# A change to a kernel

A Trainium2 kernel in raw Bass. Each change is traced through the code before it is run; then its result is given, and at the end why.

## The inputs

From the reference program:

~~~python
kernel_name = 'mk_adj_preln_d2_adj_512_702b9b'
_drawn_inputs = setup_inputs
def setup_inputs(seed: int = 0):
    np.random.seed(seed)
    _w = jnp.asarray
    def _rec_inputs():
        import jax
        import jax.numpy as jnp
        _gk = jax.random.key(seed)
        x = -0.0002928 + 1 * jax.random.normal(jax.random.fold_in(_gk, 1), (4096, 512), jnp.float32)
        _w = (1.0 + jnp.arange(4096, dtype=jnp.float32)) ** -0.5
        _w = _w / _w.mean()
        _pij = jnp.clip(0.00195312 * _w[:, None] * _w[None, :], 0.0, 1.0)
        _a = jax.random.uniform(jax.random.fold_in(_gk, 2), (4096, 4096)) < _pij
        _af = _a.astype(jnp.float32)
        adj = _af
        return x, adj
    x, adj = _rec_inputs()
    def _L0_gnn_setup():
        import jax, jax.numpy as jnp
        import numpy as np
        N = 8192
        D_IN = 512
        D_OUT = 512
        NEG_BIG = -9000000000000000.0
        key = jax.random.key(seed)
        kx, ka, kw, kb, kn, ke = jax.random.split(key, 6)
        x = jax.random.normal(kx, (N, D_IN), dtype=jnp.float32)
        adj = (jax.random.uniform(ka, (N, N)) > 0.9).astype(jnp.float32)
        stdv = 1.0 / np.sqrt(D_OUT)
        weight = jax.random.uniform(kw, (D_IN, D_OUT), minval=-stdv, maxval=stdv, dtype=jnp.float32)
        bias = jax.random.uniform(kb, (D_OUT,), minval=-stdv, maxval=stdv, dtype=jnp.float32)
        node_w = jax.random.uniform(kn, (D_IN, 1), minval=-1.0, maxval=1.0, dtype=jnp.float32)
        stdv_e = 1.0 / np.sqrt(D_IN)
        edge_w = jax.random.uniform(ke, (D_IN, D_IN), minval=-stdv_e, maxval=stdv_e, dtype=jnp.float32)
        return {'x': x, 'adj': adj, 'weight': weight, 'bias': bias, 'node_w': node_w, 'edge_w': edge_w}
    _L0_gnn_all = _L0_gnn_setup()
    _L0_gnn_in = {k: v for k, v in _L0_gnn_all.items() if k in ('weight', 'bias', 'node_w', 'edge_w', )}
    del _L0_gnn_all
    def _L1_gnn_setup():
        import jax, jax.numpy as jnp
        import numpy as np
        key = jax.random.key(seed)
        k1, k2, k3 = jax.random.split(key, 3)
        N, D_in, D_out = (8192, 512, 512)
        features = jax.random.normal(k1, (N, D_in), dtype=jnp.float32)
        adj = jax.random.uniform(k2, (N, N), dtype=jnp.float32)
        limit = float(np.sqrt(6.0 / (D_in + D_out)))
        weight = jax.random.uniform(k3, (D_in, D_out), dtype=jnp.float32, minval=-limit, maxval=limit)
        return {'features': features, 'adj': adj, 'weight': weight}
    _L1_gnn_all = _L1_gnn_setup()
    _L1_gnn_in = {k: v for k, v in _L1_gnn_all.items() if k in ('weight', )}
    del _L1_gnn_all
    return {
        "x": x,
        "adj": adj,
        "L0_gnn_weight": _L0_gnn_in["weight"],
        "L0_gnn_bias": _L0_gnn_in["bias"],
        "L0_gnn_node_w": _L0_gnn_in["node_w"],
        "L0_gnn_edge_w": _L0_gnn_in["edge_w"],
        "L1_gnn_weight": _L1_gnn_in["weight"],
    }
def setup_inputs(seed=0):
    import zlib
    import numpy as np
    out = dict(_drawn_inputs(seed))
    spreads = {}
    factors = {'L0_gnn_weight': 29.767, 'L0_gnn_node_w': 28.863, 'L0_gnn_edge_w': 35.327}
    for name, (base, spread) in spreads.items():
        noise = np.random.default_rng([zlib.crc32(name.encode()), seed]).standard_normal(out[name].shape)
        drawn = base * np.exp(spread * noise) if base else spread * noise
        out[name] = jnp.asarray(drawn.astype(out[name].dtype))
    for name, factor in factors.items():
        out[name] = (out[name] * factor).astype(out[name].dtype)
    return out
~~~

## The kernel

This version passes the check below. Parts that the changes do not touch are left out, as marked.

~~~python
from contextlib import ExitStack
import concourse.bass as bass
from concourse import mybir
import numpy as np
P = 128
N, D = 4096, 512
TILES = N // P
KD = D // P
CW = 512
CHUNKS = N // CW
BPC = CW // P
GT = 4
GROUPS = TILES // GT
EPS = 1e-5
NEG_BIG = -9000000000000000.0
H_SCALE = 64.0
W_SCALE = 64.0
G_SCALE = 8.0
S_SCALE = 16.0
P_SCALE = 256.0
Y_SCALE = 64.0
E_SCALE = G_SCALE * G_SCALE
AHEAD = 2
SUPER = CW // P
SUPERS = TILES // SUPER
class Row:
    def __init__(self, R, s, par):
        self.R, self.s, self.par = R, s, par
        self.tile = s * 2 + (SUPER * R + par)
        self.last = isinstance(s, int) and self.tile == TILES - 1
        computed, moved = CHUNKS - R, CHUNKS - 1 - R
        self.computed0 = s * (2 * computed) + (sum(SUPER * (CHUNKS - r) for r in range(R)) + par * computed)
        self.moved0 = s * (2 * moved) + (sum(SUPER * (CHUNKS - 1 - r) for r in range(R)) + par * moved)
        self.moved_half = s * moved + sum(SUPER // 2 * (CHUNKS - 1 - r) for r in range(R))
        self.loaded_half = s * R + sum(SUPER // 2 * r for r in range(R))
    def score_bank(self, c):
        return (self.par * (CHUNKS - self.R) + c - self.R) % 2
    def moved_slot(self, c):
        return (self.par * (CHUNKS - 1 - self.R) + c - self.R - 1) % 2
    def moved_uses(self, c):
        return self.moved_half + (self.par * (CHUNKS - 1 - self.R) + c - self.R - 1) // 2
    def loaded_slot(self, c):
        return (self.par * self.R + c) % 2
    def loaded_uses(self, c):
        return self.loaded_half + (self.par * self.R + c) // 2
def wait_from(engine, semaphore, value):
    if isinstance(value, int) and value <= 0:
        return
    engine.wait_ge(semaphore, value)
def build_program(nc, x, adj, weight, bias, node_w, edge_w, weight1, out):
    f32, f16 = mybir.dt.float32, mybir.dt.float16
    ALU, ACT, AX = mybir.AluOpType, mybir.ActivationFunctionType, mybir.AxisListType
    adjT_dram = nc.dram_tensor("adjT_scratch", (TILES, P, N), f16, kind="Internal").ap()
    y_dram = nc.dram_tensor("y_scratch", (TILES, P, 2, D), f16, kind="Internal").ap()
    scores_dram = nc.dram_tensor("scores_scratch", (TILES, P, N), f32, kind="Internal").ap()
    x1_dram = nc.dram_tensor("x1_scratch", (TILES, P, D), f32, kind="Internal").ap()
    x_groups = x.rearrange("(g t p) d -> g p t d", t=GT, p=P)
    x_tiles = x.rearrange("(t p) d -> t p d", p=P)
    adj_tiles = adj.rearrange("(t p) n -> t p n", p=P)
    out_tiles = out.rearrange("(t p) d -> t p d", p=P)
    with ExitStack() as ctx:
        def sb(name, shape, dt):
            return ctx.enter_context(nc.sbuf_tensor(name, shape, dt))
        def sem(name):
            return ctx.enter_context(nc.semaphore(name))
        gT_hi = sb("gT_hi", [P, KD, N], f16)
        gT_lo = sb("gT_lo", [P, KD, N], f16)
        s_hi = sb("s_hi", [P, TILES, D], f16)
        s_lo = sb("s_lo", [P, TILES, D], f16)
        probs = sb("probs", [P, N], f32)
        adj_sb = sb("adj_sb", [P, 2, N], f32)
        w1_hl = sb("w1_hl", [P, 2, KD, D], f16)
        shared = sb("shared", [P, 8192], f16)
# ... lines 74 to 83 left out
        ones = sb("ones", [P, P], f32)
# ... lines 85 to 101 left out
        row_max = sb("row_max", [P, 1], f32)
        neg_max = sb("neg_max", [P, 1], f32)
        chunk_sum = sb("chunk_sum", [P, 2, CHUNKS], f32)
        row_sum = sb("row_sum", [P, 1], f32)
        row_rec = sb("row_rec", [P, 1], f32)
        row_fac = sb("row_fac", [P, 1], f32)
        edge_hl = shared[:, 0:4096].rearrange("p (h k n) -> p h k n", h=2, k=KD)
        w_hl = shared[:, 4096:8192].rearrange("p (h k n) -> p h k n", h=2, k=KD)
        hT = probs[:, :].bitcast(f16).rearrange("p (s h k n) -> p s h k n", s=2, h=2, k=KD)
        xg = adj_sb[:, 0, :].rearrange("p (s t d) -> p s t d", s=2, t=GT)
        hg = adj_sb[:, 1, :].rearrange("p (s t d) -> p s t d", s=2, t=GT)
        stage_edge = s_lo[:, 24:32, :].rearrange("p a b -> p (a b)").bitcast(f32)
        stage_w = s_hi[:, 24:32, :].rearrange("p a b -> p (a b)").bitcast(f32)
        stage_w1 = s_hi[:, 16:24, :].rearrange("p a b -> p (a b)").bitcast(f32)
        penalty = shared[:, 0:1024].bitcast(mybir.dt.bfloat16).rearrange("p (s n) -> p s n", s=2)
        adj_16 = shared[:, 1024:2048].rearrange("p (s n) -> p s n", s=2)
# ... lines 118 to 121 left out
        y_hi = gT_hi[:, :, :].rearrange("p k n -> p (k n)").rearrange("p (j d) -> p j d", d=D)
        y_lo = gT_lo[:, :, :].rearrange("p k n -> p (k n)").rearrange("p (j d) -> p j d", d=D)
        adjT_grp = [adj_sb[:, :, :].rearrange("p s n -> p (s n)").bitcast(f16).rearrange("p (t n) -> p t n", t=GT),
                    s_hi[:, :, :].rearrange("p j d -> p (j d)").rearrange("p (t n) -> p t n", t=GT)]
        x1_grp = probs[:, :].rearrange("p (s t d) -> p s t d", s=2, t=GT)
        out_grp = s_lo[:, :, :].rearrange("p j d -> p (j d)").bitcast(f32).rearrange(
            "p (s t d) -> p s t d", s=4, t=GT)
        banks = ctx.enter_context(nc.psum_tensor("banks", [P, 8, 512], f32))
        hT_ps = [banks[:, b, :] for b in (0, 1)]
        g_ps = [banks[:, b, :] for b in (2, 3)]
        s_ps = [banks[:, b, :] for b in (4, 5)]
        node_ps = banks[:, 6, :]
        score_ps = [banks[:, b, :] for b in (0, 1)]
        pT_ps = [banks[:, b, :] for b in (2, 3)]
# ... lines 136 to 172 left out
        penalty_made = sem("penalty_made")
        score_done = sem("score_done")
        masked = sem("masked")
# ... lines 176 to 187 left out
        adj_16_made = sem("adj_16_made")
# ... lines 189 to 200 left out
        y_lo_made = sem("y_lo_made")
        y_stored = sem("y_stored")
        Y_LOADS = [(0, 16), (16, 28), (28, 31), (31, 32)]
        y_in = [sem(f"y_in{n}") for n in range(len(Y_LOADS))]
        adjT_in = [sem("adjT_in0"), sem("adjT_in1")]
        x1_in = [sem("x1_in0"), sem("x1_in1")]
        z_done = sem("z_done")
        relu_made = sem("relu_made")
        out_made = sem("out_made")
        out_stored = [sem("out_stored0"), sem("out_stored1")]
        block = ctx.enter_context(nc.Block())
        def steps(engine, step, unroll_last=False):
            for par in range(2):
                step(par, Row(0, 0, par))
            for par in range(2):
                step(2 + par, Row(0, 1, par))
            for R in range(1, SUPERS):
                if unroll_last and R == SUPERS - 1:
                    for s in range(SUPER // 2):
                        for par in range(2):
                            row = Row(R, s, par)
                            step(row.tile, row)
                else:
                    with engine.Fori(0, SUPER // 2) as s:
                        for par in range(2):
                            row = Row(R, s, par)
                            step(row.tile, row)
        def parts(i, row):
            if isinstance(i, int):
                return row is not None, 1 <= i <= TILES, i >= 2
            return True, True, True
        @block.sync
        def _(sp):
# ... lines 234 to 250 left out
            def load_adj(i, slot, hf):
                cols = slice(hf * N // 2, (hf + 1) * N // 2)
                sp.dma_start(adj_sb[:, slot, cols], adj_tiles[bass.ds(i, 1), :, cols].rearrange("o p n -> (o p) n")
                             ).then_inc(adj_in[slot][hf], 16)
            def load_x(i):
                sp.dma_start(x_sb[:, :], x_tiles[bass.ds(i, 1)].rearrange("o p d -> (o p) d")).then_inc(x_in, 16)
# ... lines 257 to 260 left out
            def load_scores(row, c):
                i = row.tile
                sp.wait_ge(masked, i * CHUNKS + (c - 1 if c >= 2 else 0))
                sp.dma_start(loaded[:, row.loaded_slot(c), :],
                             scores_dram[bass.ds(i, 1), :, c * CW:(c + 1) * CW].rearrange("o p n -> (o p) n")
                             ).then_inc(loaded_in[row.loaded_slot(c)], 16)
            def store_scoresT(row, c):
                slot = row.moved_slot(c)
                sp.wait_ge(scoresT_made, row.moved0 + c - row.R)
                sp.dma_start(scores_dram[c * BPC:(c + 1) * BPC, :, bass.ds(row.tile * P, P)].rearrange("b p n -> p b n"),
                             scoresT_sb[:, slot]).then_inc(scoresT_out[slot], 16)
            def store_y(y):
                sp.wait_ge(y_lo_made, y + 1)
                sp.dma_start(y_dram[bass.ds(y, 1)].rearrange("o p h d -> (o p) h d"), y_out[:, :, :]).then_inc(y_stored, 16)
            def step(i, row=None):
                scores, products, layer1 = parts(i, row)
                R = row.R if row else 0
                if scores and R:
                    for sl in range(2):
                        sp.wait_ge(scoresT_out[sl], 16 * sum(SUPER // 2 * (CHUNKS - 1 - r) for r in range(R)))
                    for c in range(min(R, 2)):
                        load_scores(row, c)
                if layer1:
                    sp.wait_ge(x1_made, i - 1)
                    sp.dma_start(x1_dram[bass.ds(i - 2, 1)].rearrange("o p d -> (o p) d"), x_sb[:, :]).then_inc(x1_out, 16)
                if scores and not products:
                    sp.wait_ge(hT_done, GROUPS * KD)
                    load_adj(1, 1, 0)
                    load_adj(1, 1, 1)
                for c in range(2, CHUNKS):
                    if scores and products and not row.last and c in (4, 7):
                        sp.wait_ge(probs_made, i * CHUNKS - (4 if c == 4 else 0))
                        load_adj(i + 1, 1 - row.par, 0 if c == 4 else 1)
                    if scores and c < R:
                        load_scores(row, c)
                    if scores and c > R + 1:
                        store_scoresT(row, c - 1)
                    if layer1 and products and c == 5:
                        sp.wait_ge(x1_out, (i - 1) * 16)
                        sp.wait_ge(h1_made, i - 1)
                        load_x(i - 1)
                if scores and R < CHUNKS - 1:
                    store_scoresT(row, CHUNKS - 1)
                if layer1:
                    store_y(i - 2)
            steps(sp, step, unroll_last=True)
            def load_y(n):
                a, b = Y_LOADS[n]
                for hl, to in ((0, y_hi), (1, y_lo)):
                    sp.dma_start(to[:, a:b, :], y_dram[a:b, :, hl, :].rearrange("j p d -> p j d")).then_inc(y_in[n], 16)
            def load_adjT(G, slot):
                sp.dma_start(adjT_grp[slot], adjT_dram[bass.ds(G * GT, GT)].rearrange("t p n -> p t n")).then_inc(adjT_in[slot], 16)
            def load_x1(G, slot):
                sp.dma_start(x1_grp[:, slot], x1_dram[bass.ds(G * GT, GT)].rearrange("t p d -> p t d")).then_inc(x1_in[slot], 16)
# ... lines 315 to 335 left out
            def group(G, slot, ahead):
                if ahead:
                    sp.wait_ge(z_done, G * GT + GT)
                    load_adjT(G + 2, slot)
                for t in range(GT):
                    sp.wait_ge(out_made, G * GT + t + 1)
                    sp.dma_start(out_tiles[bass.ds(G * GT + t, 1)].rearrange("o p d -> (o p) d"),
                                 out_grp[:, slot, t]).then_inc(out_stored[slot], 16)
                if ahead:
                    load_x1(G + 2, slot)
            with sp.Fori(0, GROUPS // 2 - 1) as s:
                group(s * 2, 0, True)
                group(s * 2 + 1, 1, True)
            group(GROUPS - 2, 0, False)
            group(GROUPS - 1, 1, False)
            for sl in range(2):
                sp.wait_ge(out_stored[sl], GROUPS // 2 * GT * 16)
        @block.gpsimd
        def _(pool):
            nc.gpsimd.memset(ident[:, :], 0.0).then_inc(ident_made, 1)
            pool.wait_ge(ident_made, 1)
            nc.gpsimd.affine_select(out=ident[:, :], in_=ident[:, :], compare_op=ALU.not_equal, fill=1.0,
                                    base=0, pattern=[[-1, P]], channel_multiplier=1).then_inc(ident_made, 1)
            pool.wait_ge(ident_made, 2)
            nc.gpsimd.tensor_copy(ident_16[:, :], ident[:, :]).then_inc(ident_made, 1)
            nc.gpsimd.memset(half[:, :], -0.5).then_inc(ones_made, 1)
            nc.gpsimd.memset(ones[:, :], 1.0).then_inc(ones_made, 1)
            pool.wait_ge(ones_made, 2)
            with pool.Fori(0, GROUPS) as g:
                pool.wait_ge(var_made, g + 1)
                nc.gpsimd.tensor_tensor(rough[:, :], var_eps[:, :], half[:, :], ALU.pow).then_inc(rough_made, 1)
            pool.wait_ge(bias_in, 16)
            def copy_g(i):
                for hl, src in ((0, gT_hi), (1, gT_lo)):
                    nc.gpsimd.tensor_copy(g_cur[:, hl], src[:, :, bass.ds(i * P, P)]).then_inc(g_cur_made, 1)
            pool.wait_ge(g_lo_made, GROUPS * KD)
            pool.wait_ge(g_hi_made, GROUPS * KD)
            copy_g(0)
            def cast_adj(i, par, chunks):
                for c in chunks:
                    if c % 4 == 0:
                        pool.wait_ge(adj_in[par][c // 4], (i - par) * 8 + 16)
                    wait_from(pool, adjT_done, i * CHUNKS + c - 1)
                    nc.gpsimd.tensor_tensor(adj_16[:, c % 2], adj_sb[:, par, c * CW:(c + 1) * CW],
                                            ones[:, 0:1].to_broadcast((P, CW)), ALU.mult).then_inc(adj_16_made, 1)
            pool.wait_ge(node_done, GROUPS)
            cast_adj(0, 0, [0])
            def step(i, row=None):
                scores, products, layer1 = parts(i, row)
                par = row.par if row else 0
                if scores:
                    cast_adj(i, par, range(1, 4))
                if layer1:
                    pool.wait_ge(var_made, i - 1 + GROUPS)
                    nc.gpsimd.tensor_tensor(rough[:, 0:1], var_eps[:, 0:1], half[:, 0:1], ALU.pow).then_inc(rough_made, 1)
                if scores:
                    cast_adj(i, par, range(4, CHUNKS))
                if products:
                    pool.wait_ge(x_in, i * 16)
                    nc.gpsimd.tensor_tensor(x_sb[:, :], x_sb[:, :], bias_sb[:, :], ALU.add).then_inc(xb_made, 1)
                if scores and not row.last:
                    cast_adj(i + 1, 1 - par, [0])
                    pool.wait_ge(score_done, row.computed0 + CHUNKS - row.R)
                    copy_g(i + 1)
            steps(pool, step, unroll_last=True)
            step(TILES)
            step(TILES + 1)
        @block.scalar
        def _(act):
            def hi_of_weight(to, src, arrived):
                act.wait_ge(arrived, 16)
                nc.scalar.activation(to, src, ACT.Copy, scale=W_SCALE).then_inc(w_hi_made, 1)
# ... lines 408 to 410 left out
            def hT_hi(g, k, slot):
                act.wait_ge(hT_done, g * KD + k + 1)
                wait_from(act, node_done, g - 1)
                nc.scalar.activation(hT[:, slot, 0, k], hT_ps[k % 2], ACT.Relu).then_inc(hT_hi_made, 1)
# ... lines 415 to 433 left out
            def exp_chunk(c, par):
                piece = probs[:, c * CW:(c + 1) * CW]
                nc.scalar.activation(piece, piece, ACT.Exp, bias=neg_max[:, :], scale=1.0 / E_SCALE,
                                     accum_out=chunk_sum[:, par, c:c + 1]).then_inc(exp_made, 1)
            def copy_scoresT(row, c):
                act.wait_ge(scoresT_done, row.moved0 + c - row.R)
                slot = row.moved_slot(c)
                wait_from(act, scoresT_out[slot], row.moved_uses(c) * 16)
                nc.scalar.activation(scoresT_sb[:, slot].rearrange("p b n -> p (b n)"), scoresT_ps,
                                     ACT.Copy).then_inc(scoresT_made, 1)
            def store_adjT(i, pair):
                act.wait_ge(adjT_made, i * CHUNKS + 2 * pair + 2)
                act.dma_start(adjT_dram[bass.ds(i, 1), :, pair * 1024:(pair + 1) * 1024].rearrange("o p n -> (o p) n"),
                              adjT_sb[:, pair % 2, :]).then_inc(adjT_out[pair % 2], 16)
            def step(i, row=None):
                scores, products, layer1 = parts(i, row)
                par = row.par if row else 0
                first = isinstance(i, int) and i == 0
                for c in range(CHUNKS):
                    if scores and c in (2, 4, 6):
                        store_adjT(i, c // 2 - 1)
                    if products:
                        n = (i - 1) * CHUNKS + c
                        act.wait_ge(pT_done, n + 1)
                        wait_from(act, att_done, n - 1)
                        nc.scalar.activation(pT_hi[:, c % 2].rearrange("p b n -> p (b n)"), pT_ps[c % 2], ACT.Copy,
                                             scale=P_SCALE).then_inc(pT_hi_made, 1)
                        if c + AHEAD < CHUNKS:
                            exp_chunk(c + AHEAD, 1 - par)
                    if scores and c > row.R:
                        act.wait_ge(masked, i * CHUNKS + c + 1)
                        wait_from(act, scoresT_done, row.moved0 + c - row.R - 2)
                        nc.scalar.activation(raw[:, row.moved_slot(c), :], score_ps[row.score_bank(c)],
                                             ACT.Copy).then_inc(raw_made, 1)
                    if scores and c > row.R + 1:
                        copy_scoresT(row, c - 1)
                    if scores:
                        act.wait_ge(adjT_done, i * CHUNKS + c + 1)
                        if c % 2 == 0:
                            wait_from(act, adjT_out[(c // 2) % 2], (i * 2 + c // 4) * 16)
                        nc.scalar.activation(adjT_sb[:, (c // 2) % 2, (c % 2) * CW:(c % 2 + 1) * CW], adjT_ps,
                                             ACT.Copy).then_inc(adjT_made, 1)
                    if layer1 and c == 6:
                        act.wait_ge(h1T_done, i - 1)
                        nc.scalar.activation(h1T[:, 0].rearrange("p k n -> p (k n)"), h1T_ps, ACT.Relu).then_inc(h1T_hi_made, 1)
                    if first and c == 4:
                        act.wait_ge(node_step, 3)
                        nc.scalar.activation(node_att[:, :], logits[:, :], ACT.Exp, bias=node_neg[:, :],
                                             accum_out=node_sum[:, :]).then_inc(node_exp_made, 1)
                if scores:
                    store_adjT(i, CHUNKS // 2 - 1)
                    act.wait_ge(max_step, i * 2 + 2)
                    for c in range(AHEAD):
                        exp_chunk(c, par)
                    if row.R < CHUNKS - 1:
                        copy_scoresT(row, CHUNKS - 1)
                if layer1:
                    act.wait_ge(y_done, i - 1)
                    wait_from(act, y_stored, (i - 2) * 16)
                    nc.scalar.activation(y_out[:, 0], y_ps, ACT.Copy,
                                         scale=Y_SCALE / (H_SCALE * W_SCALE)).then_inc(y_hi_made, 1)
# ... lines 495 to 497 left out
            def group(G, slot):
                for t in range(GT):
                    act.wait_ge(z_done, G * GT + t + 1)
                    nc.scalar.activation(out_grp[:, slot, t], banks[:, slot * GT + t, :], ACT.Relu,
                                         scale=1.0 / Y_SCALE).then_inc(relu_made, 1)
            group(0, 0)
            group(1, 1)
            with act.Fori(1, GROUPS // 2) as s:
                for slot in range(2):
                    act.wait_ge(out_stored[slot], s * GT * 16)
                    group(s * 2 + slot, slot)
        @block.vector
        def _(dve):
            def lo_of(to, src, scale, hi, made):
                nc.vector.scalar_tensor_tensor(out=to, in0=src, scalar=scale, in1=hi,
                                               op0=ALU.mult, op1=ALU.subtract).then_inc(made, 1)
            def newton_step(n, width):
                nc.vector.tensor_tensor(newton[:, 0:width], rough[:, 0:width], rough[:, 0:width], ALU.mult).then_inc(stats_made, 1)
                dve.wait_ge(stats_made, n + 1)
                nc.vector.tensor_tensor(newton[:, 0:width], newton[:, 0:width], var_eps[:, 0:width], ALU.mult).then_inc(stats_made, 1)
                dve.wait_ge(stats_made, n + 2)
                nc.vector.tensor_scalar(newton[:, 0:width], newton[:, 0:width], -0.5 * H_SCALE, 1.5 * H_SCALE,
                                        ALU.mult, ALU.add).then_inc(stats_made, 1)
                dve.wait_ge(stats_made, n + 3)
                nc.vector.tensor_tensor(rstd[:, 0:width], newton[:, 0:width], rough[:, 0:width], ALU.mult).then_inc(stats_made, 1)
                dve.wait_ge(stats_made, n + 4)
            GROUP_STATS = GT + 1 + 4
            def gather_stats(g, slot):
                for t in range(GT):
                    nc.vector.bn_stats(stats[:, t, :], xg[:, slot, t]).then_inc(stats_made, 1)
# ... lines 528 to 539 left out
            def hT_lo(g, k, slot):
                dve.wait_ge(hT_hi_made, g * KD + k + 1)
                nc.vector.scalar_tensor_tensor(out=hT[:, slot, 1, k], in0=hT_ps[k % 2], scalar=0.0, in1=hT[:, slot, 0, k],
                                               op0=ALU.max, op1=ALU.subtract).then_inc(hT_lo_made, 1)
# ... lines 544 to 593 left out
            project(GROUPS - 1, 1, False, None)
            dve.wait_ge(logits_made, GROUPS)
            nc.vector.tensor_reduce(out=node_col[:, :], in_=logits[:, :], axis=AX.X, op=ALU.max).then_inc(node_step, 1)
            dve.wait_ge(node_step, 1)
            nc.vector.tensor_scalar(node_row[:, :], ones[:, :], node_col[:, :], None, ALU.mult).then_inc(node_step, 1)
            def make_penalty(i, c, par):
                if c % 4 == 0:
                    dve.wait_ge(adj_in[par][c // 4], (i - par) * 8 + 16)
                wait_from(dve, masked, i * CHUNKS + c - 1)
                nc.vector.tensor_scalar(penalty[:, c % 2], adj_sb[:, par, c * CW:(c + 1) * CW], 0.0,
                                        NEG_BIG * E_SCALE, ALU.is_le, ALU.mult).then_inc(penalty_made, 1)
            def times_adj(i, c, par):
                dve.wait_ge(exp_made, i * CHUNKS + c + 1)
                piece = probs[:, c * CW:(c + 1) * CW]
                nc.vector.tensor_tensor(piece, piece, adj_sb[:, par, c * CW:(c + 1) * CW], ALU.mult).then_inc(probs_made, 1)
            def wait_for_scores(i, row, c):
                if c < row.R:
                    dve.wait_ge(loaded_in[row.loaded_slot(c)], row.loaded_uses(c) * 16 + 16)
                    dve.wait_ge(pT_done, (i - 1) * CHUNKS + c + 1)
                else:
                    dve.wait_ge(score_done, row.computed0 + c - row.R + 1)
                dve.wait_ge(penalty_made, i * CHUNKS + c + 1)
            STATS0 = GROUPS * GROUP_STATS
            TILE_STATS = 2 + 4
            def step(i, row=None):
                scores, products, layer1 = parts(i, row)
                par = row.par if row else 0
                first = isinstance(i, int) and i == 0
                if scores:
                    make_penalty(i, 0, par)
                for c in range(CHUNKS):
                    if layer1 and c == 1:
                        dve.wait_ge(stats_made, STATS0 + (i - 2) * TILE_STATS + 1)
                    if scores and c == CHUNKS - 1:
                        wait_for_scores(i, row, c)
                    if products:
                        dve.wait_ge(pT_hi_made, (i - 1) * CHUNKS + c + 1)
# ... lines 631 to 638 left out
                        make_penalty(i, c + 1, par)
                    if scores:
                        source = loaded[:, row.loaded_slot(c), :] if c < row.R else score_ps[row.score_bank(c)]
                        nc.vector.tensor_tensor_reduce(probs[:, c * CW:(c + 1) * CW], source, penalty[:, c % 2],
                                                       1.0, -3.0e38, ALU.add, ALU.max,
                                                       chunk_max[:, c:c + 1]).then_inc(masked, 1)
                    if layer1 and c == 0:
                        dve.wait_ge(x1_made, i - 1)
                        nc.vector.bn_stats(stats[:, 0, :], x_sb[:, :]).then_inc(stats_made, 1)
                    if layer1 and c == 1:
                        base = STATS0 + (i - 2) * TILE_STATS
                        dve.wait_ge(stats_made, base + 2)
                        nc.vector.tensor_scalar(var_eps[:, 0:1], moments[:, 0, 1:2], EPS, None, ALU.add).then_inc(var_made, 1)
                    if layer1 and c == 3:
                        base = STATS0 + (i - 2) * TILE_STATS
                        dve.wait_ge(rough_made, i - 1 + GROUPS)
                        newton_step(base + 2, 1)
                        wait_from(dve, h1T_done, i - 2)
                        nc.vector.tensor_scalar(h1_sb[:, :], x_sb[:, :], moments[:, 0, 0:1], rstd[:, 0:1],
                                                ALU.subtract, ALU.mult).then_inc(h1_made, 1)
                    if layer1 and c == 6:
                        dve.wait_ge(h1T_hi_made, i - 1)
                        nc.vector.scalar_tensor_tensor(out=h1T[:, 1].rearrange("p k n -> p (k n)"), in0=h1T_ps, scalar=0.0,
                                                       in1=h1T[:, 0].rearrange("p k n -> p (k n)"),
                                                       op0=ALU.max, op1=ALU.subtract).then_inc(h1T_lo_made, 1)
                    if first and c == 2:
                        dve.wait_ge(node_row_done, 1)
                        nc.vector.tensor_reduce(out=node_neg[:, :], in_=y_ps[:, 0:P], axis=AX.X, op=ALU.max,
                                                negate=True).then_inc(node_step, 1)
                    if first and c == 6:
                        dve.wait_ge(node_total_done, 1)
                        nc.vector.reciprocal(node_rec[:, :], y_ps[:, 0:1]).then_inc(node_step, 1)
                        dve.wait_ge(node_step, 4)
                        nc.vector.tensor_scalar(node_att[:, :], node_att[:, :], node_rec[:, :], 1.0 / (P_SCALE * S_SCALE),
                                                ALU.mult, ALU.mult).then_inc(node_step, 1)
                if scores:
                    dve.wait_ge(masked, i * CHUNKS + CHUNKS)
                    nc.vector.tensor_reduce(out=row_max[:, :], in_=chunk_max[:, :], axis=AX.X, op=ALU.max).then_inc(max_step, 1)
                    dve.wait_ge(max_step, i * 2 + 1)
                    nc.vector.tensor_scalar(neg_max[:, :], row_max[:, :], -1.0 / E_SCALE, None, ALU.mult).then_inc(max_step, 1)
                    for c in range(AHEAD):
                        times_adj(i, c, par)
                if layer1:
                    dve.wait_ge(y_hi_made, i - 1)
                    lo_of(y_out[:, 1], y_ps, Y_SCALE / (H_SCALE * W_SCALE), y_out[:, 0], y_lo_made)
                if products:
                    base = (i - 1) * 3
                    if isinstance(i, int) and i == 1:
                        dve.wait_ge(node_step, 5)
                    nc.vector.reduce_sum(out=row_sum[:, :], in_=chunk_sum[:, 1 - par, :], axis=AX.X).then_inc(sum_step, 1)
                    dve.wait_ge(sum_step, base + 1)
                    nc.vector.reciprocal(row_rec[:, :], row_sum[:, :]).then_inc(sum_step, 1)
                    dve.wait_ge(sum_step, base + 2)
                    nc.vector.tensor_tensor(row_fac[:, :], row_rec[:, :], node_att[:, bass.ds(i - 1, 1)], ALU.mult).then_inc(sum_step, 1)
                    dve.wait_ge(sum_step, base + 3)
                    dve.wait_ge(xb_made, i)
                    dve.wait_ge(att_done, i * CHUNKS)
                    nc.vector.scalar_tensor_tensor(out=x_sb[:, :], in0=att_ps, scalar=row_fac[:, :], in1=x_sb[:, :],
                                                   op0=ALU.mult, op1=ALU.add).then_inc(x1_made, 1)
            steps(dve, step)
            step(TILES)
            step(TILES + 1)
            with dve.Fori(0, GROUPS // 2) as s:
                for slot in range(2):
                    dve.wait_ge(x1_in[slot], s * 16 + 16)
                    for t in range(GT):
                        dve.wait_ge(relu_made, (s * 2 + slot) * GT + t + 1)
                        nc.vector.tensor_tensor(out_grp[:, slot, t], out_grp[:, slot, t], x1_grp[:, slot, t],
                                                ALU.add).then_inc(out_made, 1)
        @block.tensor
        def _(pe):
            def product(bank, stationary, moving, done):
                for k in range(KD):
                    for n, (a, b) in enumerate(((0, 0), (0, 1), (1, 0))):
                        last = nc.tensor.matmul(bank, stationary(a, k), moving(b, k), start=(k == 0 and n == 0),
                                                stop=(k == KD - 1 and n == 2))
                last.then_inc(done, 1)
            def transposed(bank, block_of, done, identity=ident):
                for b in range(BPC):
                    last = nc.tensor.transpose(bank[:, b * P:(b + 1) * P], block_of(b), identity[:, :])
                last.then_inc(done, 1)
            def transpose_h(g, k, slot):
                pe.wait_ge(h_made, g * GT + GT)
                wait_from(pe, hT_lo_made, g * KD + k - 1)
                transposed(hT_ps[k % 2], lambda t: hg[:, slot, t, k * P:(k + 1) * P], hT_done)
# ... lines 724 to 753 left out
            def transpose_scores(row, c):
                m = row.moved0 + c - row.R - 1
                pe.wait_ge(raw_made, m + 1)
                wait_from(pe, scoresT_made, m)
                transposed(scoresT_ps, lambda b: raw[:, row.moved_slot(c), b * P:(b + 1) * P], scoresT_done)
            def add_products(i, c):
                n = (i - 1) * CHUNKS + c
                pe.wait_ge(pT_lo_made, n + 1)
                if c == 0:
                    wait_from(pe, x1_made, i - 1)
                for b in range(BPC):
                    j = c * BPC + b
                    for m, (pT, s) in enumerate(((pT_hi, s_hi), (pT_hi, s_lo), (pT_lo, s_hi))):
                        last = nc.tensor.matmul(att_ps, pT[:, c % 2, b, :], s[:, j, :], start=(j == 0 and m == 0),
                                                stop=(j == TILES - 1 and m == 2))
                last.then_inc(att_done, 1)
            def step(i, row=None):
                scores, products, layer1 = parts(i, row)
                par = row.par if row else 0
                first = isinstance(i, int) and i == 0
                for c in range(CHUNKS):
                    if products:
                        n = (i - 1) * CHUNKS + c
                        pe.wait_ge(probs_made, n + 1)
                        wait_from(pe, pT_lo_made, n - 1)
                        transposed(pT_ps[c % 2], lambda b: probs[:, c * CW + b * P:c * CW + (b + 1) * P], pT_done)
                    if scores and c >= row.R:
                        k = c - row.R
                        if k == 0:
                            pe.wait_ge(g_cur_made, i * 2 + 2)
                        wait_from(pe, masked, i * CHUNKS + (c - 1 if k >= 2 else 0))
                        wait_from(pe, raw_made, row.moved0 + (k - 2 if k >= 2 else 0))
                        product(score_ps[row.score_bank(c)], lambda a, k: g_cur[:, a, k, :],
                                lambda b, k: (gT_hi, gT_lo)[b][:, k, c * CW:(c + 1) * CW], score_done)
                        if k >= 2:
                            transpose_scores(row, c - 1)
                    if scores:
                        pe.wait_ge(adj_16_made, i * CHUNKS + c + 1)
                        wait_from(pe, adjT_made, i * CHUNKS + c)
                        transposed(adjT_ps, lambda b: adj_16[:, c % 2, b * P:(b + 1) * P], adjT_done, ident_16)
                    if layer1 and c == 5:
                        pe.wait_ge(h1_made, i - 1)
                        wait_from(pe, y_lo_made, i - 2)
                        transposed(h1T_ps, lambda k: h1_sb[:, k * P:(k + 1) * P], h1T_done)
                    if layer1 and c == 7:
                        pe.wait_ge(h1T_lo_made, i - 1)
                        product(y_ps, lambda a, k: h1T[:, a, k, :], lambda b, k: w1_hl[:, b, k, :], y_done)
                    if first and c == 0:
                        pe.wait_ge(node_step, 2)
                        nc.tensor.matmul(y_ps[:, 0:P], node_row[:, :], ident[:, :], start=True, stop=True).then_inc(node_row_done, 1)
                    if first and c == 5:
                        pe.wait_ge(node_exp_made, 1)
                        nc.tensor.matmul(y_ps[:, 0:1], ones[:, :], node_sum[:, :], start=True, stop=True).then_inc(node_total_done, 1)
                    if products and c >= 1:
                        add_products(i, c - 1)
                if scores and row.R < CHUNKS - 1:
                    transpose_scores(row, CHUNKS - 1)
                if products:
                    add_products(i, CHUNKS - 1)
# ... lines 813 to 816 left out
            def group(G, slot, first=False):
                for j in range(TILES):
                    if first:
                        for n, (a, b) in enumerate(Y_LOADS):
                            if j == a:
                                pe.wait_ge(y_in[n], 32)
                    for t in range(GT):
                        for m, y in enumerate((y_hi, y_lo)):
                            last = nc.tensor.matmul(banks[:, slot * GT + t, :], adjT_grp[slot][:, t, j * P:(j + 1) * P],
                                                    y[:, j, :], start=(j == 0 and m == 0), stop=(j == TILES - 1 and m == 1))
                        if j == TILES - 1:
                            last.then_inc(z_done, 1)
            pe.wait_ge(adjT_in[0], 16)
            group(0, 0, first=True)
            pe.wait_ge(adjT_in[1], 16)
            group(1, 1)
            with pe.Fori(1, GROUPS // 2) as s:
                for slot in range(2):
                    pe.wait_ge(adjT_in[slot], s * 16 + 16)
                    pe.wait_ge(relu_made, (s * 2 + slot - 1) * GT)
                    group(s * 2 + slot, slot)
_INS = ["x", "adj", "L0_gnn_weight", "L0_gnn_bias", "L0_gnn_node_w", "L0_gnn_edge_w", "L1_gnn_weight"]
def kernel(**inputs):
    import concourse.bacc as bacc
    from concourse.bass_utils import run_bass_kernel_spmd
    nc = bacc.Bacc("TRN2", target_bir_lowering=False, num_devices=1, dynamic_dma_scratch_size=1024)
    arrays, args = {}, []
    for name in _INS:
        a = np.ascontiguousarray(inputs[name])
        arrays[f"in_{name}"] = a
        args.append(nc.dram_tensor(f"in_{name}", a.shape, mybir.dt.from_np(a.dtype), kind="ExternalInput").ap())
    out = nc.dram_tensor("out", (N, D), mybir.dt.float32, kind="ExternalOutput").ap()
    build_program(nc, *args, out)
    results = run_bass_kernel_spmd(nc, [arrays], core_ids=[0])
    return results.results[0]["out"]
~~~

## The check

Each version is built for the chip and then run in the instruction-level simulator with its race detector on. The run must end, and the outputs must be finite and agree with the reference within bounds. A version can fail by a data race, a semaphore race, a deadlock, NaN or inf, wrong values, a read of memory that it has not written, or a refusal by the build. The simulator fills memory that was never written with NaN and refuses most reads of bytes that still belong to an earlier tile.

## Change 1, to the kernel above

~~~diff
--- before.py
+++ after.py
@@ -105,6 +105,10 @@
         row_sum = sb("row_sum", [P, 1], f32)
         row_rec = sb("row_rec", [P, 1], f32)
         row_fac = sb("row_fac", [P, 1], f32)
+        odd_chunk = sb("odd_chunk", [P, CHUNKS], f32)
+        odd_tile = sb("odd_tile", [P, TILES], f32)
+        odd_row = sb("odd_row", [P, 1], f32)
+        odd_count = sb("odd_count", [P, 1], mybir.dt.int32)
         edge_hl = shared[:, 0:4096].rearrange("p (h k n) -> p h k n", h=2, k=KD)
         w_hl = shared[:, 4096:8192].rearrange("p (h k n) -> p h k n", h=2, k=KD)
         hT = probs[:, :].bitcast(f16).rearrange("p (s h k n) -> p s h k n", s=2, h=2, k=KD)
@@ -126,6 +130,11 @@
         x1_grp = probs[:, :].rearrange("p (s t d) -> p s t d", s=2, t=GT)
         out_grp = s_lo[:, :, :].rearrange("p j d -> p (j d)").bitcast(f32).rearrange(
             "p (s t d) -> p s t d", s=4, t=GT)
+        exact_adj = adj_sb[:, 0, :]
+        exact_adjT = adj_sb[:, 1, :]
+        exact_y = [s_hi[:, :, :].rearrange("p j d -> p (j d)").bitcast(f32).rearrange("p (j d) -> p j d", d=D),
+                   s_lo[:, :, :].rearrange("p j d -> p (j d)").bitcast(f32).rearrange("p (j d) -> p j d", d=D)]
+        exact_x1, exact_out = probs[:, 0:D], probs[:, D:2 * D]
         banks = ctx.enter_context(nc.psum_tensor("banks", [P, 8, 512], f32))
         hT_ps = [banks[:, b, :] for b in (0, 1)]
         g_ps = [banks[:, b, :] for b in (2, 3)]
@@ -208,6 +217,20 @@
         relu_made = sem("relu_made")
         out_made = sem("out_made")
         out_stored = [sem("out_stored0"), sem("out_stored1")]
+        odd_made = sem("odd_made")
+        odd_tile_made = sem("odd_tile_made")
+        odd_row_made = sem("odd_row_made")
+        odd_total_done = sem("odd_total_done")
+        odd_count_made = sem("odd_count_made")
+        exact_y_made = sem("exact_y_made")
+        exact_adj_in = sem("exact_adj_in")
+        exact_x1_in = sem("exact_x1_in")
+        exact_adjT_done = sem("exact_adjT_done")
+        exact_adjT_made = sem("exact_adjT_made")
+        exact_z_done = sem("exact_z_done")
+        exact_relu_made = sem("exact_relu_made")
+        exact_out_made = sem("exact_out_made")
+        exact_stored = sem("exact_stored")
         block = ctx.enter_context(nc.Block())
         def steps(engine, step, unroll_last=False):
             for par in range(2):
@@ -350,6 +373,18 @@
             group(GROUPS - 1, 1, False)
             for sl in range(2):
                 sp.wait_ge(out_stored[sl], GROUPS // 2 * GT * 16)
+            sp.wait_ge(odd_count_made, 1)
+            with sp.If(sp.value_load(odd_count[0:1, 0:1]) > 0):
+                with sp.Fori(0, TILES) as i:
+                    sp.wait_ge(exact_adjT_done, i * CHUNKS)
+                    sp.dma_start(exact_adj, adj_tiles[bass.ds(i, 1)].rearrange("o p n -> (o p) n")).then_inc(exact_adj_in, 16)
+                    sp.wait_ge(exact_stored, i * 16)
+                    sp.dma_start(exact_x1, x1_dram[bass.ds(i, 1)].rearrange("o p d -> (o p) d")).then_inc(exact_x1_in, 16)
+                    sp.wait_ge(exact_out_made, i + 1)
+                    sp.dma_start(out_tiles[bass.ds(i, 1)].rearrange("o p d -> (o p) d"), exact_out).then_inc(exact_stored, 16)
+                sp.wait_ge(exact_stored, TILES * 16)
+            with sp.Else():
+                sp.wait_ge(odd_count_made, 1)
         @block.gpsimd
         def _(pool):
             nc.gpsimd.memset(ident[:, :], 0.0).then_inc(ident_made, 1)
@@ -376,6 +411,7 @@
                     if c % 4 == 0:
                         pool.wait_ge(adj_in[par][c // 4], (i - par) * 8 + 16)
                     wait_from(pool, adjT_done, i * CHUNKS + c - 1)
+                    wait_from(pool, odd_made, i * CHUNKS + c - 1)
                     nc.gpsimd.tensor_tensor(adj_16[:, c % 2], adj_sb[:, par, c * CW:(c + 1) * CW],
                                             ones[:, 0:1].to_broadcast((P, CW)), ALU.mult).then_inc(adj_16_made, 1)
             pool.wait_ge(node_done, GROUPS)
@@ -506,6 +542,20 @@
                 for slot in range(2):
                     act.wait_ge(out_stored[slot], s * GT * 16)
                     group(s * 2 + slot, slot)
+            act.wait_ge(odd_count_made, 1)
+            with act.If(act.value_load(odd_count[0:1, 0:1]) > 0):
+                with act.Fori(0, TILES) as i:
+                    for c in range(CHUNKS):
+                        if c == 0:
+                            act.wait_ge(exact_z_done, i)
+                        act.wait_ge(exact_adjT_done, i * CHUNKS + c + 1)
+                        nc.scalar.activation(exact_adjT[:, c * CW:(c + 1) * CW], banks[:, c % 2, :],
+                                             ACT.Copy).then_inc(exact_adjT_made, 1)
+                    act.wait_ge(exact_z_done, i + 1)
+                    act.wait_ge(exact_stored, i * 16)
+                    nc.scalar.activation(exact_out, banks[:, 2, :], ACT.Relu, scale=1.0 / Y_SCALE).then_inc(exact_relu_made, 1)
+            with act.Else():
+                act.wait_ge(odd_count_made, 1)
         @block.vector
         def _(dve):
             def lo_of(to, src, scale, hi, made):
@@ -599,7 +649,7 @@
             def make_penalty(i, c, par):
                 if c % 4 == 0:
                     dve.wait_ge(adj_in[par][c // 4], (i - par) * 8 + 16)
-                wait_from(dve, masked, i * CHUNKS + c - 1)
+                wait_from(dve, odd_made, i * CHUNKS + c - 1)
                 nc.vector.tensor_scalar(penalty[:, c % 2], adj_sb[:, par, c * CW:(c + 1) * CW], 0.0,
                                         NEG_BIG * E_SCALE, ALU.is_le, ALU.mult).then_inc(penalty_made, 1)
             def times_adj(i, c, par):
@@ -613,14 +663,24 @@
                 else:
                     dve.wait_ge(score_done, row.computed0 + c - row.R + 1)
                 dve.wait_ge(penalty_made, i * CHUNKS + c + 1)
+            def compare_adj(i, c, par):
+                dve.wait_ge(adj_16_made, i * CHUNKS + c + 1)
+                dve.wait_ge(masked, i * CHUNKS + c + 1)
+                nc.vector.scalar_tensor_tensor(out=penalty[:, c % 2], in0=adj_sb[:, par, c * CW:(c + 1) * CW], scalar=1.0,
+                                               in1=adj_16[:, c % 2], op0=ALU.mult, op1=ALU.not_equal,
+                                               accum_out=odd_chunk[:, c:c + 1]).then_inc(odd_made, 1)
             STATS0 = GROUPS * GROUP_STATS
             TILE_STATS = 2 + 4
             def step(i, row=None):
                 scores, products, layer1 = parts(i, row)
                 par = row.par if row else 0
                 first = isinstance(i, int) and i == 0
+                last = isinstance(i, int) and i == TILES
                 if scores:
                     make_penalty(i, 0, par)
+                if last:
+                    dve.wait_ge(odd_tile_made, TILES)
+                    nc.vector.tensor_reduce(out=odd_row[:, :], in_=odd_tile[:, :], axis=AX.X, op=ALU.add).then_inc(odd_row_made, 1)
                 for c in range(CHUNKS):
                     if layer1 and c == 1:
                         dve.wait_ge(stats_made, STATS0 + (i - 2) * TILE_STATS + 1)
@@ -642,6 +702,7 @@
                         nc.vector.tensor_tensor_reduce(probs[:, c * CW:(c + 1) * CW], source, penalty[:, c % 2],
                                                        1.0, -3.0e38, ALU.add, ALU.max,
                                                        chunk_max[:, c:c + 1]).then_inc(masked, 1)
+                        compare_adj(i, c, par)
                     if layer1 and c == 0:
                         dve.wait_ge(x1_made, i - 1)
                         nc.vector.bn_stats(stats[:, 0, :], x_sb[:, :]).then_inc(stats_made, 1)
@@ -665,6 +726,9 @@
                         dve.wait_ge(node_row_done, 1)
                         nc.vector.tensor_reduce(out=node_neg[:, :], in_=y_ps[:, 0:P], axis=AX.X, op=ALU.max,
                                                 negate=True).then_inc(node_step, 1)
+                    if last and c == 3:
+                        dve.wait_ge(odd_total_done, 1)
+                        nc.vector.tensor_scalar(odd_count[:, :], y_ps[:, 0:1], 1.0, None, ALU.mult).then_inc(odd_count_made, 1)
                     if first and c == 6:
                         dve.wait_ge(node_total_done, 1)
                         nc.vector.reciprocal(node_rec[:, :], y_ps[:, 0:1]).then_inc(node_step, 1)
@@ -678,6 +742,9 @@
                     nc.vector.tensor_scalar(neg_max[:, :], row_max[:, :], -1.0 / E_SCALE, None, ALU.mult).then_inc(max_step, 1)
                     for c in range(AHEAD):
                         times_adj(i, c, par)
+                    dve.wait_ge(odd_made, i * CHUNKS + CHUNKS)
+                    nc.vector.tensor_reduce(out=odd_tile[:, bass.ds(i, 1)], in_=odd_chunk[:, :], axis=AX.X,
+                                            op=ALU.add).then_inc(odd_tile_made, 1)
                 if layer1:
                     dve.wait_ge(y_hi_made, i - 1)
                     lo_of(y_out[:, 1], y_ps, Y_SCALE / (H_SCALE * W_SCALE), y_out[:, 0], y_lo_made)
@@ -705,6 +772,20 @@
                         dve.wait_ge(relu_made, (s * 2 + slot) * GT + t + 1)
                         nc.vector.tensor_tensor(out_grp[:, slot, t], out_grp[:, slot, t], x1_grp[:, slot, t],
                                                 ALU.add).then_inc(out_made, 1)
+            dve.wait_ge(odd_count_made, 1)
+            with dve.If(dve.value_load(odd_count[0:1, 0:1]) > 0):
+                dve.wait_ge(z_done, TILES)
+                for sl in range(2):
+                    dve.wait_ge(out_stored[sl], GROUPS // 2 * GT * 16)
+                for h in range(2):
+                    rows = slice(h * TILES // 2, (h + 1) * TILES // 2)
+                    nc.vector.tensor_tensor(exact_y[h], y_hi[:, rows, :], y_lo[:, rows, :], ALU.add).then_inc(exact_y_made, 1)
+                with dve.Fori(0, TILES) as i:
+                    dve.wait_ge(exact_x1_in, i * 16 + 16)
+                    dve.wait_ge(exact_relu_made, i + 1)
+                    nc.vector.tensor_tensor(exact_out, exact_out, exact_x1, ALU.add).then_inc(exact_out_made, 1)
+            with dve.Else():
+                dve.wait_ge(odd_count_made, 1)
         @block.tensor
         def _(pe):
             def product(bank, stationary, moving, done):
@@ -771,6 +852,7 @@
                 scores, products, layer1 = parts(i, row)
                 par = row.par if row else 0
                 first = isinstance(i, int) and i == 0
+                last = isinstance(i, int) and i == TILES
                 for c in range(CHUNKS):
                     if products:
                         n = (i - 1) * CHUNKS + c
@@ -794,6 +876,8 @@
                     if layer1 and c == 5:
                         pe.wait_ge(h1_made, i - 1)
                         wait_from(pe, y_lo_made, i - 2)
+                        if last:
+                            pe.wait_ge(odd_count_made, 1)
                         transposed(h1T_ps, lambda k: h1_sb[:, k * P:(k + 1) * P], h1T_done)
                     if layer1 and c == 7:
                         pe.wait_ge(h1T_lo_made, i - 1)
@@ -801,6 +885,10 @@
                     if first and c == 0:
                         pe.wait_ge(node_step, 2)
                         nc.tensor.matmul(y_ps[:, 0:P], node_row[:, :], ident[:, :], start=True, stop=True).then_inc(node_row_done, 1)
+                    if last and c == 2:
+                        pe.wait_ge(odd_row_made, 1)
+                        pe.wait_ge(y_lo_made, i - 2)
+                        nc.tensor.matmul(y_ps[:, 0:1], ones[:, :], odd_row[:, :], start=True, stop=True).then_inc(odd_total_done, 1)
                     if first and c == 5:
                         pe.wait_ge(node_exp_made, 1)
                         nc.tensor.matmul(y_ps[:, 0:1], ones[:, :], node_sum[:, :], start=True, stop=True).then_inc(node_total_done, 1)
@@ -835,6 +923,27 @@
                     pe.wait_ge(adjT_in[slot], s * 16 + 16)
                     pe.wait_ge(relu_made, (s * 2 + slot - 1) * GT)
                     group(s * 2 + slot, slot)
+            pe.wait_ge(odd_count_made, 1)
+            with pe.If(pe.value_load(odd_count[0:1, 0:1]) > 0):
+                pe.wait_ge(relu_made, TILES)
+                pe.wait_ge(exact_y_made, 2)
+                with pe.Fori(0, TILES) as i:
+                    for c in range(CHUNKS):
+                        if c == 0:
+                            pe.wait_ge(exact_adj_in, i * 16 + 16)
+                        if c >= 2:
+                            pe.wait_ge(exact_adjT_made, i * CHUNKS + c - 1)
+                        transposed(banks[:, c % 2, :], lambda b: exact_adj[:, c * CW + b * P:c * CW + (b + 1) * P],
+                                   exact_adjT_done)
+                    pe.wait_ge(exact_adjT_made, i * CHUNKS + CHUNKS)
+                    pe.wait_ge(exact_relu_made, i)
+                    for j in range(TILES):
+                        last = nc.tensor.matmul(banks[:, 2, :], exact_adjT[:, j * P:(j + 1) * P],
+                                                exact_y[j // (TILES // 2)][:, j % (TILES // 2), :],
+                                                start=(j == 0), stop=(j == TILES - 1))
+                    last.then_inc(exact_z_done, 1)
+            with pe.Else():
+                pe.wait_ge(odd_count_made, 1)
 _INS = ["x", "adj", "L0_gnn_weight", "L0_gnn_bias", "L0_gnn_node_w", "L0_gnn_edge_w", "L1_gnn_weight"]
 def kernel(**inputs):
     import concourse.bacc as bacc
~~~

### Trace

1. Hunks in order.
- SBUF: `odd_chunk` [P,8], `odd_tile` [P,32], `odd_row` [P,1], `odd_count` int32 [P,1].
- Views: `exact_adj`/`exact_adjT` on `adj_sb`, `exact_y` on `s_hi`/`s_lo`, `exact_x1`/`exact_out` on `probs`.
- Fourteen semaphores.
- SP, ACT, DVE and PE tails: a wait on `odd_count_made`, a `value_load`, and an If/Else with an exact fp32 second layer.
- Pool `cast_adj`: an extra wait on `odd_made`.
- DVE `make_penalty`: the wait on `masked` becomes one on `odd_made`.
- DVE: new `compare_adj`, per-tile `tensor_reduce` into `odd_tile`, `odd_row` at i=32, `odd_count` at i=32 c=3.
- PE: at i=32, a matmul into `y_ps[:, 0:1]` at c=2, and a wait on `odd_count_made` before the `h1T_ps` transposes at c=5.

2. Penalty slots. Mask c reads `penalty[:, c % 2]`, then `compare_adj` overwrites it after `dve.wait_ge(masked, i * CHUNKS + c + 1)`. Next writer of that slot is `make_penalty(c+2)`, which waits `odd_made >= i*8+c+1`, the compare of c. For i=0, c=0 and 1 the value is -1 and 0, so no wait, and the slot is unused. For i=5, c=0 it waits 39: compares through tile 4 chunk 6, slot 0's last user. For c=1 it waits 40, chunk 7, slot 1. `masked` is implied by `odd_made`, so the replaced wait loses nothing.

3. Does `adj_16` get overwritten under the compare? `cast_adj` chunk c waits `odd_made >= i*8+c-1`, which is the compare of c-2 in the same slot. The PE reader stays covered by `adjT_done`. The compare's own read is behind `adj_16_made >= i*8+c+1`. Both directions are closed.

4. `adj_sb` gains a DVE reader. SP reloads slot `1 - row.par` in step i at c=4 after `probs_made >= i*8-4`, meaning tile i-1's multiply of chunk 3. That multiply is issued in step i, after the end of step i-1, where DVE executed `dve.wait_ge(odd_made, i * CHUNKS + CHUNKS)` for tile i-1. All eight compares had therefore completed. At c=7 the wait is later still. The first load of tile 1 goes into a slot that no compare has touched. The later `adjT_grp[0]` load into `adj_sb` lies partly in left-out lines; the compares of tile 31 finished before any multiply of step 32, so a wait that covered those multiplies covers them.

5. Is there a cycle between Pool and DVE? Step i, middle trip i=10. Pool casts 1..3 (values 80..82 for `odd_made`), then waits `var_made`. DVE supplies that at c=1, needing only compares 0 and 1. Pool then produces `rough_made`; DVE needs it at c=3, after compare 3, whose cast precedes the `var_made` wait. Cast 4 waits `odd_made >= 83` (compare 2) and `adjT_done >= 83` (PE chunk 2). PE chunk 2 needs `masked >= 81` at most, plus ACT copy of chunk 1, which needs mask 1. No term looks forward.

6. Pool's end of step: it waits `x_in >= 160` before casting tile 11 chunk 0. SP issues that load in its step 10 at c=5 after `h1_made >= 9`, made by DVE at c=3. From Pool, compare 7 of tile 10 needs only cast 7, already issued. Cast (11,0) waits `odd_made >= 87`, compare 6. SP's own waits before c=5 ask for `x1_made` at 9, for `probs_made` at 76, for `masked` at 80 and for moved scores, all behind available compares. First trip: cast (0,0) is in the preamble and its wait is -1; no product exists in step 0. Last trip: `row.last` on Pool stops further casts. This closes.

7. `odd_chunk`. The eight compares of tile i write all eight columns, the reduce waits `odd_made >= 8i+8`. Could the next tile's compare 0 write it under the reduce? Between them, mask (i+1,0) is issued after the reduce and compare 0 waits for that mask's `masked` increment. The Trainium skill gives VectorE a strict FIFO queue and a drain that holds an operation's start until the pipe is empty, but warns that the drain does not secure a read-after-write. This case is a write after a read with a completed later operation between, so the reduce has finished reading.

8. `odd_tile` has one column per tile, 32 increments, and the i=32 reduction waits `odd_tile_made >= 32`. All columns are written first. `last` is true only for the call `step(TILES)`, since row.tile reaches 31.

9. Step 32 handshake. `parts(32, None)` gives scores false, products and layer1 true. DVE makes `odd_row` at once. PE at c=2 first needs `probs_made` for chunk 2, part of left-out lines for its issue point in DVE; the ACT code exps chunk c+2 at c, so the multiply belongs to DVE c=0 or so, before DVE c=3. PE then waits `y_lo_made >= 30`. Steps 2..31 produce 30 increments, so the last reader of `y_ps` is done; the ACT reader precedes it via `y_hi_made`. DVE c=3 waits `odd_total_done`, an increment PE gives at c=2, with no need for DVE c=3. DVE's c=3 waits on `pT_hi_made` need PE c=3, which follows without any wait on `odd_count`. PE c=5 waits `odd_count_made`, given at DVE c=3. No deadlock. If `h1T_ps` shares the bank of `y_ps` (allocation left out), that wait keeps the readers apart.

10. Operand rules. The matmul is fp32 `ones` by [P,1], the same form as the `node_sum` one. `odd_count` is an int32 SBUF write from PSUM, allowed. `compare_adj` has fp32 and fp16 SBUF inputs starting at partition 0, bf16 output and fp32 accumulator. Does `accum_out` add? The builder's reduction rule is not printed; with adj exactly 0 or 1, fp16 is exact, every comparison gives 0, and a sum of zeros is 0.

11. Tail. With count 0, all four engines take Else, whose wait is already met. Each `value_load` follows `odd_count_made >= 1`. SP's final stores are still waited on above the If. The exact branch is built though not run: `exact_y[h]` is [P,16,512] fp32 from 16384 halves, matching 16 rows of `y_hi`; `exact_adjT` is [P,4096]; bank 2 takes [P,512]. Pool has no part in it. The name `last` in PE `step` is a separate local from the one in `product` and in the branch, so no increment goes to a boolean.

12. Space grows by 168 bytes per partition before padding; the total includes left-out tensors and cannot be formed. Fourteen more semaphores raise no visible shortage.

13. Weighing: no race or cycle follows. The riskiest new access is `compare_adj`'s overwrite of `penalty` together with its read of `adj_16`; `wait_from(dve, odd_made, i * CHUNKS + c - 1)` and its Pool counterpart close it. Residual risk is the builder's treatment of `accum_out`, `value_load` and the branches. The forecast is a pass.

Verdict before the run: it passes the check (chance of passing: 80 in 100).

### Result

The version passed the check.

## Why change 1 passed

A near version failed with a data race:

~~~text
RaceCondition: Single-core race (core 0)
WRITE(shared) without proper synchronization with prior op WRITE(shared) which is DVE instruction #251, but this WRITE is only synchronized with DVE instructions through #250.
[cut]
~~~

From that version to this one:

~~~diff
--- before.py
+++ after.py
@@ -650,5 +650,5 @@
                 if c % 4 == 0:
                     dve.wait_ge(adj_in[par][c // 4], (i - par) * 8 + 16)
-                wait_from(dve, masked, i * CHUNKS + c - 1)
+                wait_from(dve, odd_made, i * CHUNKS + c - 1)
                 nc.vector.tensor_scalar(penalty[:, c % 2], adj_sb[:, par, c * CW:(c + 1) * CW], 0.0,
                                         NEG_BIG * E_SCALE, ALU.is_le, ALU.mult).then_inc(penalty_made, 1)
~~~

The likeliest break is the reuse of `penalty[:, c % 2]`. Before the change, its last user was the masking read, so `masked` covered the next `make_penalty`. The preceding write had completed too, because `wait_for_scores` waits `penalty_made`.

`compare_adj` now writes its result to the same slot after waiting for that mask, so the slot's last user is a write that increments `odd_made`. In this version `make_penalty` for chunk c waits `odd_made` at `i * CHUNKS + c - 1`, which is the compare of chunk c-2. For i=5, c=2 the value is 41, the compare of chunk 0.

The near version differs only in waiting `masked` at the same value. That reaches the mask of chunk c-2, not the compare behind it. The message reports a write to `shared`, the tensor holding `penalty`, synchronised only through DVE #250, while the prior write is DVE #251. Likely #250 is the mask, #251 the compare, and the reported write the next `make_penalty`. Both writes are on VectorE.

The message sets the rule: issue order on VectorE did not count as synchronisation between two writes, and a wait or an explicit drain must cover the last writer. The simulator pass does not prove the chip's behaviour.

The trace in hindsight. Step 2 decided it: it gave the compare of c as the slot's last user and tied the next write to it with the right counts.

Step 5 has one false clause: for i=10, "ACT copy of chunk 1, which needs mask 1". Tile 10 has R=2, and ACT waits for the mask only under `c > row.R`, so chunk 1 has no such wait there; the absence of a cycle stands.

Step 9 guessed DVE's multiply placement ("c=0 or so") from left-out lines, and step 4 leaned on a left-out wait for the `adjT_grp[0]` load. The pass settles for the simulator that the build accepts `accum_out`, `value_load` and the branches. Which branch ran is not printed, so the exact branch counts as not run.

To carry over. When a change adds a second operation that writes over a buffer after its former last reader, check that a wait or an explicit drain ahead of the next writer covers the added operation, even when all of them run on VectorE.
